# A change to a kernel

A Trainium2 kernel in raw Bass. Each change is traced through the code before it is run; then its result is given, and at the end why.

## The inputs

From the reference program:

~~~python
kernel_name = 'mk_sandwich_d1_jaxref_r8_f99f95'
~~~

The reference program's inputs, by name, type and shape:

~~~text
L0_attn_x: float32 [2, 2048, 128]
L0_attn_wq: float32 [128, 16, 8]
L0_attn_wk: float32 [128, 16, 8]
L0_attn_wv: float32 [128, 16, 8]
L0_attn_wo: float32 [128, 128]
L0_attn_omega: float32 [32, 8]
L0_attn_ln1_g: float32 [128]
L0_attn_ln1_b: float32 [128]
L0_attn_w1: float32 [128, 512]
L0_attn_b1: float32 [512]
L0_attn_w2: float32 [512, 128]
L0_attn_b2: float32 [128]
L0_attn_ln2_g: float32 [128]
L0_attn_ln2_b: float32 [128]
L0_ffn_shared_w1: float32 [512, 128]
L0_ffn_shared_w2: float32 [128, 512]
L0_ffn_experts_w1: float32 [8, 512, 128]
L0_ffn_experts_w2: float32 [8, 128, 512]
L0_ffn_gate_w: float32 [8, 128]
~~~

## The kernel

This version passes the check below. Parts that the changes do not touch are left out, as marked.

~~~python
from contextlib import ExitStack
import concourse.bass as bass
from concourse import mybir
F32 = mybir.dt.float32
F32R = mybir.dt.float32r
F16 = mybir.dt.float16
BF16 = mybir.dt.bfloat16
I32 = mybir.dt.int32
U32 = mybir.dt.uint32
ALU = mybir.AluOpType
ACT = mybir.ActivationFunctionType
AX_X = mybir.AxisListType.X
P = 128
D = 128
B, S = 2, 2048
T = 4
GW = T * P
GB = S // GW
NG = B * GB
NT = GB * T
H, K, M = 16, 8, 32
HM = H * M
CH = HM // P
HC = H // CH
KE = K + 1
VW = H * KE
FF = 512
FC = FF // P
E = 8
HID = 512
EC = HID // P
SCALE = float(K) ** -0.25
DELTA = 1e-6 * float(M) ** 0.5
EPS_IN, EPS_OUT = 1e-5, 1e-6
LN_EPS = [EPS_IN, EPS_OUT, EPS_OUT, EPS_IN, EPS_IN]
TOPK = 2
BW = 2 * P
UNROLL = 8
NBLK = -(-(TOPK * B * S // BW + E - 1) // UNROLL) * UNROLL
CAP = B * S + BW
SPARE = S * TOPK
XROWS = E * CAP + SPARE
RESULTS = TOPK * B * S
YROWS = RESULTS + E * BW + SPARE
RW = D + 4
GATE_AT, ID_AT = D, D + 1
assert NBLK * BW - RESULTS <= SPARE
def build(nc, xs, ys, sh, x, wqkv, wqkT, omT, wo, cols, rows, w1, w2, ew1T, ew2T, gwT, out):
# ... lines 49 to 51 left out
    with ExitStack() as ctx:
        def sb(name, shape, dt=F32):
            return ctx.enter_context(nc.sbuf_tensor(name, shape, dt))
        def psum(name):
            return ctx.enter_context(nc.psum_tensor(name, [P, 512], F32))
        def sem(name):
            return ctx.enter_context(nc.semaphore(name))
        X = sb("X", [P, NG, GW])
        XN = sb("XN", [P, GB, GW])
        XTH = sb("XTH", [P, 2, GW], F32R)
        XTL = sb("XTL", [P, 2, GW], F32R)
        WA = H * K * 3 + 2 * HM
        WH = sb("WH", [P, WA], F32R)
        WL = sb("WL", [P, WA], F32R)
# ... lines 66 to 84 left out
        SQ = sb("SQ", [P, 2, 2 * D])
        XFT = SQ[:].rearrange("p a d -> p (a d)")
        VX = sb("VX", [P, 3, H, KE])
        MX = sb("MX", [P, 2, 2, H])
        SS = sb("SS", [P, 2, 2, H])
        CC = sb("CC", [P, 2, 2, H])
        CHL = sb("CHL", [P, 2, 4, 2, H], F32R)
        CT = sb("CT", [64, 2, GW], F32R)
        PK = sb("PK", [P, 2, HM])
        PQT = sb("PQT", [P, GB, CH, GW])
        KVB = sb("KVB", [P, VW])
        DS = sb("DS", [P, VW])
        NB = sb("NB", [P, 2, 2, H, KE])
        RD = sb("RD", [P, 2, 2, H])
        AT = sb("AT", [P, T, H, K])
        ATX = sb("ATX", [P, 2, GW])
        ATT, X1T = ATX[:, 0, :], ATX[:, 1, :]
        MID = sb("MID", [P, 5, GW])
        R1, N1, R2 = (MID[:, i, :] for i in range(3))
        NY = [MID[:, 3, :], MID[:, 4, :]]
        HT = sb("HT", [P, FC, GW])
        XFH = sb("XFH", [P, NG, GW], F16)
        XFL = sb("XFL", [P, NG, GW], F16)
        iota8 = sb("iota8", [P, E])
        LG = sb("LG", [P, T, E])
# ... lines 110 to 112 left out
        GA = sb("GA", [P, T])
        TH = sb("TH", [P, T])
        OH = sb("OH", [P, TOPK, T, E])
        OHS = sb("OHS", [P, T, E], BF16)
        POS = sb("POS", [P, T, E])
        OHP = sb("OHP", [P, TOPK, T, E])
        SLf = sb("SLf", [P, T, TOPK])
        SLOT = sb("SLOT", [P, GB, T, TOPK], U32)
        BASE = sb("BASE", [P, E])
        IDS = sb("IDS", [P, T, TOPK])
        PL = sb("PL", [P, GB, T, TOPK, RW])
        before = sb("before", [P, P], BF16)
# ... lines 125 to 128 left out
        NK = B * S // BW
        kb = sb("kb", [P, NK])
        CNT = sb("CNT", [P, E])
        NBK = sb("NBK", [P, E])
        CE = sb("CE", [P, E])
        jb = sb("jb", [P, NBLK])
        IND, INB = (HT[:, i, 0:NBLK * E].rearrange("p (j e) -> p j e", e=E) for i in range(2))
        GTK = HT[:, 2, 0:E * NK].rearrange("p (e k) -> p e k", e=E)
        CEM = HT[:, 3, 0:E * E].rearrange("p (a e) -> p a e", a=E)
        EJ = sb("EJ", [P, NBLK])
        CSJ = sb("CSJ", [P, NBLK])
        RO = sb("RO", [P, NBLK])
        ROWf = sb("ROWf", [P, NBLK])
        ROW = sb("ROW", [P, NBLK], U32)
        EW = sb("EW", [P, NBLK], U32)
# ... lines 144 to 149 left out
        E1L = sb("E1L", [P, E + 1, HID], F16)
        E2 = sb("E2", [P, E + 1, EC, D])
        XBH, XBL = (PK[:, i, :].bitcast(F16)[:, 0:2 * BW].rearrange("p (q s) -> p q s", q=2) for i in range(2))
        st5 = sb("st5", [P, 2, T, 6])
# ... lines 154 to 157 left out
        def parts(flat, *widths):
            at = 0
            for w in widths:
                yield flat[:, at:at + w]
                at += w
# ... lines 163 to 166 left out
        XS = [v.rearrange("p (t w) -> p t w", t=2) for v in parts(pq, *[2 * RW] * UNROLL)]
        mid = MID[:].rearrange("p a f -> p (a f)")
        Y = [v.rearrange("p (t d) -> p t d", t=2) for v in parts(mid, *[2 * D] * UNROLL)]
        FIL = mid[:, 0:E * 2 * RW].rearrange("p (e a w) -> p e a w", e=E, a=2)
        YC = [mid[:, 0:2 * GW], mid[:, 2 * GW:4 * GW]]
        ST1 = ATX
        SH = [PK[:, q, :] for q in range(2)]
        AY = [HT[:, 0, :], HT[:, 1, :]]
        ACC = [HT[:, 2, :], HT[:, 3, :]]
        N5 = [XN[:, 0, :], XN[:, 1, :]]
        OUT = [XN[:, 2, :], XN[:, 3, :]]
        pT, pQKV, pPQ = psum("pT"), psum("pQKV"), psum("pPQ")
        pPK = [psum("pPK0"), psum("pPK1")]
        pF = [psum("pF0"), psum("pF1")]
        pKV = psum("pKV")
        s_x = [sem(f"x_loaded{g}") for g in range(GB)]
        s_w, s_ew1, s_w2 = sem("weights_loaded"), sem("expert_w1_loaded"), sem("expert_w2_loaded")
        s_stage = [sem(f"staged{i}") for i in range(2)]
        s_const, s_prep_p, s_prep_v = sem("pool_constants"), sem("prep_products"), sem("prep_by_dve")
# ... lines 186 to 199 left out
        s_aT, s_att, s_wo, s_r1 = sem("attn_turned"), sem("attn_copied"), sem("wo_done"), sem("res1")
        s_nT, s_x1t, s_up, s_ge, s_dn, s_r2 = (sem(n) for n in (
            "n1_turned", "x1t", "up_done", "gelu_done", "down_done", "res2"))
        s_n2g, s_y2, s_x1 = sem("n2_times_g"), sem("y_ready"), sem("x1_ready")
# ... lines 204 to 211 left out
        s_tab, s_fil, s_fill = sem("table_step"), sem("filler_rows_step"), sem("fillers_written")
        s_ssq, s_sc = sem("w1_squares_summed"), sem("scale_step")
        s_eh, s_el = sem("w1_hi"), sem("w1_lo")
        s_su, s_ss1, s_sd, s_sh = sem("shared_up"), sem("shared_silu"), sem("shared_down"), sem("shared_copied")
        s_bx = [sem(f"block_loaded{q}") for q in range(UNROLL)]
        s_bT, s_bh, s_bl, s_u, s_si, s_do, s_y = (sem(n) for n in (
# ... lines 218 to 224 left out
        NLOADS = 9
        NCONST = 34
        NPREP = 13
        def wait(eng, s, value):
            if not isinstance(value, int) or value > 0:
                eng.wait_ge(s, value)
        def tiles(buf):
            return lambda t: buf[:, t * D:(t + 1) * D]
        def row(buf, n):
            return buf[:, bass.ds(n, 1), :].rearrange("p n f -> p (n f)")
        STAGGER, STAGES = 2, 20
        def pipeline(stage):
            for step in range(STAGGER * (GB - 1) + STAGES):
                for g in range(GB):
                    if 0 <= step - STAGGER * g < STAGES:
                        stage(g, step - STAGGER * g)
        block = ctx.enter_context(nc.Block())
        @block.sync
        def _(sp):
# ... lines 244 to 256 left out
            for g in range(GB):
                sp.wait_ge(s_x[g], 16)
                sp.dma_start(X[:, GB + g, :], x_v[GB + g]).then_inc(s_x[g], 16)
            sp.dma_start(E2[:], ew2T).then_inc(s_w2, 16)
            with sp.Fori(0, B) as b:
                for g in range(GB):
                    sp.wait_ge(s_sh, b * GB + g + 1)
                    sp.dma_start(sh[bass.ds(b * GB + g, 1)].rearrange("n p f -> (n p) f"), SH[g % 2]).then_inc(s_shst[g % 2], 16)
            sp.wait_ge(s_batch, B + 1)
# ... lines 266 to 279 left out
            def load_blocks(j):
                for q in range(UNROLL):
                    row = sp.value_load(ROW[0:1, bass.ds(j * UNROLL + q, 1)], min_val=0, max_val=XROWS - BW)
                    wait(sp, s_ysc[q], j * 32)
                    sp.dma_start(XS[q], xs[bass.ds(row, BW)].rearrange("(p a) w -> p a w", a=2)).then_inc(s_bx[q], 16)
# ... lines 285 to 289 left out
            def load_results(i):
                for q in range(2):
                    wait(sp, s_ya, i * 2 + q - 1)
                    wait(sp, s_acc, i * 2 + q - 1)
                    sp.dma_start(SH[q], sh[bass.ds(i * 2 + q, 1)].rearrange("n p f -> (n p) f")).then_inc(s_shst[q], 16)
                    sp.dma_start(YC[q], ys_v[bass.ds(i * 2 + q, 1)].rearrange("n p f -> (n p) f")).then_inc(s_yc[q], 16)
# ... lines 296 to 299 left out
        def _(pool):
            eng = nc.gpsimd
            count = [0]
            def const(ins):
                count[0] += 1
                ins.then_inc(s_const, 1)
            def settle():
                pool.wait_ge(s_const, count[0])
# ... lines 308 to 324 left out
            def selector(dst, offset):
                const(eng.affine_select(out=dst[0:64].rearrange("p (h m) -> p h m", m=M),
                                        in_=sel_a[0:64].rearrange("p (h m) -> p h m", m=M),
                                        compare_op=ALU.is_equal, fill=0.0, base=-offset,
                                        pattern=[[-1, H], [0, M]], channel_multiplier=1))
            sel4 = [HT[:, i, :] for i in range(4)]
            for i in range(4):
                selector(sel4[i], i * H)
# ... lines 333 to 337 left out
            settle()
            ints = HT[:, 0, 0:E + E + NK + NBLK].bitcast(I32)
            i8, iec, ikb, ijb = parts(ints, E, E, NK, NBLK)
            ids = HT[:, 1, 0:T * TOPK].bitcast(I32)
            const(eng.iota(i8, pattern=[[1, E]], base=0, channel_multiplier=0))
            const(eng.iota(iec, pattern=[[CAP, E]], base=0, channel_multiplier=0))
# ... lines 344 to 365 left out
            def hold(s, value, at=1):
                pool.wait_ge(s, value)
                return eng.tensor_tensor(held[:, at:at + 1], halves[:, 0:1], halves[:, 1:2], ALU.add)
            roots = [0]
            def rstd(b, j, g):
                pool.wait_ge(s_mv[j], b * GB + g + 1)
                eng.tensor_tensor(ve[:, j, g, :], mv[:, j, g, :, 1], eps[:, int(LN_EPS[j] == EPS_OUT), :],
                                  ALU.add).then_inc(s_ve, 1)
                roots[0] += 1
                pool.wait_ge(s_ve, b * (5 * GB) + roots[0])
                eng.tensor_tensor(rs[:, j, g, :], ve[:, j, g, :], halves[:], ALU.pow).then_inc(s_rs[j], 1)
            def affine(b, g, s_in, src, dst, gain, bias, s_mid, s_end):
                pool.wait_ge(s_in, b * GB + g + 1)
                d, n = (v.rearrange("p (t d) -> p t d", t=T) for v in (dst, src))
                eng.tensor_tensor(d, n, gain.unsqueeze(1).to_broadcast([P, T, D]), ALU.mult).then_inc(s_mid, 1)
                pool.wait_ge(s_mid, b * GB + g + 1)
                eng.tensor_tensor(d, d, bias.unsqueeze(1).to_broadcast([P, T, D]), ALU.add).then_inc(s_end, 1)
            def scatter_rows(g):
                for t in range(T):
                    for a in range(TOPK):
                        eng.indirect_dma_start(xs, bass.IndirectOffsetOnAxis(SLOT[:, g, t, a:a + 1], 0),
                                               PL[:, g, t, a, :], None).then_inc(s_scat[g], 16)
# ... lines 388 to 419 left out
            def scatter_results(j):
                for q in range(UNROLL):
                    pool.wait_ge(s_take, j * UNROLL + q + 1)
                    hold(s_y, j * UNROLL + q + 1, at=2).then_inc(s_take, 1)
                    for t in range(2):
                        eng.indirect_dma_start(ys, bass.IndirectOffsetOnAxis(XS[q][:, t, ID_AT:ID_AT + 1].bitcast(U32), 0),
                                               Y[q][:, t, :], None).then_inc(s_ysc[q], 16)
# ... lines 427 to 429 left out
            with pool.Fori(0, NG // 2) as i:
# ... lines 431 to 435 left out
                for q in range(2):
# ... lines 437 to 440 left out
                    eng.tensor_tensor(rs5[:, q], ve5[:, q], halves[:], ALU.pow).then_inc(s_rs5, 1)
        @block.tensor
        def _(pe):
            def three(o, a, b_, stop=True):
                nc.tensor.matmul(o, a[0], b_[0], start=True, stop=False)
                nc.tensor.matmul(o, a[0], b_[1], start=False, stop=False)
                return nc.tensor.matmul(o, a[1], b_[0], start=False, stop=stop)
            def turn(bank, src):
                for t in range(T):
                    m = nc.tensor.transpose(bank[:, t * P:(t + 1) * P], src(t), ident[:])
                return m
            pe.wait_ge(s_prep_v, 2)
            for i in range(2):
                nc.tensor.matmul(pF[i][:], wqkT_s[:, i, :], omBD_f, start=True, stop=True).then_inc(s_prep_p, 1)
            pe.wait_ge(s_prep_v, NPREP)
            def turn_xn(b, g):
                pe.wait_ge(s_no[0], b * GB + g + 1)
                turn(pT, lambda t: XN[:, g, t * P:(t + 1) * P]).then_inc(s_xT, 1)
            w = lambda a, n: [v[:, a:a + n] for v in (WH, WL)]
            def xt(i):
                return [v[:, i // T % 2, i % T * P:(i % T + 1) * P] for v in (XTH, XTL)]
            def qkv_pk(b, i):
                if i % T == 0:
                    pe.wait_ge(s_xl, b * GB + i // T + 1)
                if i:
                    pe.wait_ge(s_vx, b * NT + i)
                three(pQKV[:, 0:3 * D], xt(i), w(0, 3 * D)).then_inc(s_qkv, 1)
                if i >= 2:
                    pe.wait_ge(s_ek, b * NT + i - 1)
                three(pPK[i % 2][:], xt(i), w(3 * D + HM, HM)).then_inc(s_pk, 1)
            def pq(b, i):
                if i:
                    pe.wait_ge(s_mxq, b * NT + i)
                three(pPQ[:], xt(i), w(3 * D, HM)).then_inc(s_pq, 1)
            def turn_bias(b, i):
                g, t = i // T, i % T
                if t == 2 and g + 1 < GB:
                    pe.wait_ge(s_xl, b * GB + g + 2)
                pe.wait_ge(s_cl, b * NT + i + 1)
                nc.tensor.transpose(pT[:, 0:P], CHL[:, i % 2].rearrange("p a c h -> p (a c h)").bitcast(F32),
                                    ident[:]).then_inc(s_cT, 1)
            def bias_k(b, i):
                g, t = i // T, i % T
                pe.wait_ge(s_ct, b * NT + i + 1)
                pe.wait_ge(s_mxk, b * NT + i + 1)
                nc.tensor.matmul(pPK[i % 2][:], CT[:, g % 2, t * P:(t + 1) * P], selK[:],
                                 start=False, stop=True, skip_group_check=True).then_inc(s_pkb, 1)
            def sum_kv(b, i):
                pe.wait_ge(s_ek, b * NT + i + 1)
                pe.wait_ge(s_vx, b * NT + i + 1)
                v = VX[:, i % 3].rearrange("p h k -> p (h k)")
                nc.tensor.matmul(pKV[:, 0:VW], delta[:], v, start=(i == 0), stop=False, skip_group_check=True)
                for c in range(CH):
                    w = HC * KE
                    m = nc.tensor.matmul(pKV[:, c * w:(c + 1) * w], PK[:, i % 2, c * P:(c + 1) * P],
                                         v[:, c * w:(c + 1) * w], start=False, stop=(i == NT - 1 and c == CH - 1),
                                         skip_group_check=True)
                m.then_inc(s_kv, 1)
            def features_q(b, g):
                xt = [v[:, g % 2, :] for v in (XTH, XTL)]
                for c in range(CH):
                    if g * CH + c >= 2:
                        pe.wait_ge(s_eq, b * GB * CH + g * CH + c - 1)
                    w = [v[:, 3 * D + c * P:3 * D + (c + 1) * P] for v in (WH, WL)]
                    three(pF[c % 2][:], w, xt, stop=False)
                    nc.tensor.matmul(pF[c % 2][:], selQ[:, c * P:(c + 1) * P], CT[:, g % 2, :],
                                     start=False, stop=True).then_inc(s_fm, 1)
            with pe.Fori(0, B) as b:
# ... lines 509 to 520 left out
                        sum_kv(b, i - 2)
                    if i % T == 1 and i > 1:
                        features_q(b, i // T - 1)
                    if i % T == 2 and i < NT - T:
                        turn_xn(b, i // T + 1)
                pe.wait_ge(s_kvall, b + 1)
                nc.tensor.matmul(pT[:, 0:VW], delta[:], KVB[:], start=True, stop=True).then_inc(s_ds, 1)
                pe.wait_ge(s_dsc, b + 1)
                pe.wait_ge(s_eq, (b + 1) * GB * CH)
                def stage(g, k):
                    n = b * GB + g
                    if k == 0:
                        if g:
                            pe.wait_ge(s_nb, 2 * n)
                        w = HC * KE
                        for t in range(T):
                            for c in range(CH):
                                a = (t % 2) * VW + c * w
                                m = nc.tensor.matmul(pF[t // 2][:, a:a + w], PQT[:, g, c, t * P:(t + 1) * P],
                                                     KVB[:, c * w:(c + 1) * w], start=True, stop=True)
                            if t % 2:
                                m.then_inc(s_num, 1)
                    if k == 2:
                        if g == 1:
                            pe.wait_ge(s_att, n)
                        if g >= 2:
                            pe.wait_ge(s_x1t, n - 1)
                        pe.wait_ge(s_at, 2 * n + 2)
                        turn(pT, lambda t: AT[:, t].rearrange("p h k -> p (h k)")).then_inc(s_aT, 1)
                    if k == 3:
                        if g:
                            pe.wait_ge(s_r1, n)
                        pe.wait_ge(s_att, n + 1)
                        for t in range(T):
                            m = nc.tensor.matmul(pPQ[:, t * P:(t + 1) * P], ATT[:, t * P:(t + 1) * P], wo_s[:],
                                                 start=True, stop=True)
                        m.then_inc(s_wo, 1)
                    if k == 6:
                        pe.wait_ge(s_no[1], n + 1)
                        if g + 1 < GB:
                            pe.wait_ge(s_att, n + 2)
                        else:
                            pe.wait_ge(s_x1t, n)
                        turn(pT, lambda t: N1[:, t * P:(t + 1) * P]).then_inc(s_nT, 1)
                    if k == 7:
                        pe.wait_ge(s_x1t, n + 1)
                        for c in range(FC):
                            if g * FC + c >= 2:
                                pe.wait_ge(s_ge, n * FC + c - 1)
                            nc.tensor.matmul(pPK[c % 2][:], w1_s[:, c * P:(c + 1) * P], X1T,
                                             start=True, stop=True).then_inc(s_up, 1)
                    if k == 8:
                        if g:
                            pe.wait_ge(s_r2, n)
                        pe.wait_ge(s_ge, (n + 1) * FC)
                        for t in range(T):
                            for c in range(FC):
                                m = nc.tensor.matmul(pQKV[:, t * P:(t + 1) * P], HT[:, c, t * P:(t + 1) * P],
                                                     w2_s[:, c, :], start=(c == 0), stop=False)
                            m = nc.tensor.matmul(pQKV[:, t * P:(t + 1) * P], X1T[:, t * P:(t + 1) * P], ident[:],
                                                 start=False, stop=True)
                        m.then_inc(s_dn, 1)
                    if k == 15:
                        pe.wait_ge(s_no[4], n + 1)
                        if g:
                            pe.wait_ge(s_xfl, n)
                        turn(pKV, lambda t: PL[:, g, t, 0, 0:D]).then_inc(s_fT, 1)
                    if k == 16:
                        pe.wait_ge(s_xft, n + 1)
                        pe.wait_ge(*((s_lgc, n) if g else (s_r1, (b + 1) * GB)))
                        for t in range(T):
                            m = nc.tensor.matmul(pPQ[:, t * E:(t + 1) * E], XFT[:, t * P:(t + 1) * P], gwT_s[:],
                                                 start=True, stop=True)
                        m.then_inc(s_lg, 1)
                        pe.wait_ge(s_xfl, n + 1)
                        for c in range(EC):
                            pe.wait_ge(*((s_ss1, n * EC + c - 1) if g or c >= 2 else (s_ge, (b + 1) * GB * FC)))
                            three(pPK[c % 2][:], [v[:, 0, c * P:(c + 1) * P] for v in (E1H, E1L)],
                                  [row(XFH, n), row(XFL, n)]).then_inc(s_su, 1)
                    if k == 17:
                        pe.wait_ge(*((s_sh, n) if g else (s_r2, (b + 1) * GB)))
                        pe.wait_ge(s_w2, 16)
                        pe.wait_ge(s_ss1, (n + 1) * EC)
                        for t in range(T):
                            for c in range(EC):
                                m = nc.tensor.matmul(pQKV[:, t * P:(t + 1) * P], HT[:, c, t * P:(t + 1) * P],
                                                     E2[:, 0, c, :], start=(c == 0), stop=(c == EC - 1))
                        m.then_inc(s_sd, 1)
                    if k == 18:
                        pe.wait_ge(*((s_base, n) if g else (s_x1t, (b + 1) * GB)))
                        pe.wait_ge(s_ohs, n + 1)
                        r = pT[:, 64:64 + T * E]
                        nc.tensor.matmul(r, before[:], OHS[:].rearrange("p t e -> p (t e)"), start=True, stop=False,
                                         skip_group_check=True)
                        for t in range(T - 1):
                            nc.tensor.matmul(r[:, (t + 1) * E:].rearrange("p (t e) -> p t e", e=E), ones_b[:],
                                             OHS[:, t:t + 1, :].to_broadcast([P, T - 1 - t, E]),
                                             start=False, stop=(t == T - 2), skip_group_check=True)
                        for t in range(T):
                            m = nc.tensor.matmul(pT[:, 128:128 + E], ones_b[:], OHS[:, t, :], start=(t == 0),
                                                 stop=(t == T - 1), skip_group_check=True)
                        m.then_inc(s_rt, 1)
                pipeline(stage)
            banks = [pF[0], pF[1], pPK[0], pPK[1]]
            pe.wait_ge(s_tab, 13)
            pe.wait_ge(s_el, E + 1)
            pe.wait_ge(s_slot, NG)
            pe.wait_ge(s_sh, NG)
            turned = [pT, pKV]
            outs = [pQKV, pPQ]
            def turn_block(j, q):
                k = j * UNROLL + q
                wait(pe, s_bl, k - 1)
                pe.wait_ge(s_bx[q], j * 16 + 16)
                for t in range(2):
                    m = nc.tensor.transpose(turned[q % 2][:, t * P:(t + 1) * P], XS[q][:, t, 0:D], ident[:])
                m.then_inc(s_bT, 1)
            def weights_of(j, q):
                return pe.value_load(EW[0:1, bass.ds(j * UNROLL + q, 1)], min_val=0, max_val=E)
            def up_block(j, q, ew):
                for c in range(EC):
                    o = banks[q % 2 * 2 + c // 2][:, c % 2 * BW:(c % 2 + 1) * BW]
                    w = [v[:, bass.ds(ew, 1), c * P:(c + 1) * P].rearrange("p e h -> p (e h)") for v in (E1H, E1L)]
                    m = three(o, w, [XBH[:, q % 2, :], XBL[:, q % 2, :]])
                    if c % 2:
                        m.then_inc(s_u, 1)
            def down_block(j, q, ew):
                k = j * UNROLL + q
                wait(pe, s_y, k - 1)
                pe.wait_ge(s_si, 2 * k + 2)
                h = HT[:, q % 2 * 2:q % 2 * 2 + 2, :].rearrange("p a (c s) -> p (a c) s", s=BW)
                for t in range(2):
                    for c in range(EC):
                        w = E2[:, bass.ds(ew, 1), c, :].rearrange("p e d -> p (e d)")
                        m = nc.tensor.matmul(outs[q % 2][:, t * P:(t + 1) * P], h[:, c, t * P:(t + 1) * P], w,
                                             start=(c == 0), stop=(c == EC - 1))
                m.then_inc(s_do, 1)
            def blocks(j, last):
                for q in range(UNROLL):
                    k = j * UNROLL + q
                    wait(pe, s_si, 2 * k - 2)
                    pe.wait_ge(s_bl, k + 1)
                    if q + 1 < UNROLL:
                        turn_block(j, q + 1)
                    elif not last:
                        turn_block(j + 1, 0)
                    else:
                        nc.tensor.transpose(turned[(q + 1) % 2][:, 0:P], XS[q][:, 0, 0:D], ident[:])
                    up_block(j, q, weights_of(j, q))
                    if q:
                        down_block(j, q - 1, weights_of(j, q - 1))
                    elif not isinstance(j, int) or j:
                        down_block(j - 1, UNROLL - 1, weights_of(j - 1, UNROLL - 1))
            turn_block(0, 0)
            blocks(0, False)
            with pe.Fori(1, NBLK // UNROLL - 1) as j:
                blocks(j, False)
            j = NBLK // UNROLL - 1
            blocks(j, True)
            down_block(j, UNROLL - 1, weights_of(j, UNROLL - 1))
        @block.scalar
        def _(act):
            A = nc.scalar.activation
            def squares(b, i):
                act.wait_ge(s_qkv, b * NT + i + 1)
                if i >= 2:
                    act.wait_ge(s_ss, b * NT + i - 1)
                A(SQ[:, i % 2, :], pQKV[:, 0:2 * D], ACT.Square, scale=SCALE * 0.5 ** 0.5).then_inc(s_sq, 1)
                if i >= 3:
                    act.wait_ge(s_kv, b * NT + i - 2)
                A(VX[:, i % 3, :, 0:K], pQKV[:, 2 * D:3 * D].rearrange("p (h k) -> p h k", k=K),
                  ACT.Copy).then_inc(s_vx, 1)
            def exp_k(b, i):
                g, t = i // T, i % T
                act.wait_ge(s_cT, b * NT + i + 1)
                A(CT[:, g % 2, t * P:(t + 1) * P], pT[0:64, 0:P], ACT.Copy).then_inc(s_ct, 1)
                act.wait_ge(s_pkb, b * NT + i + 1)
                if i >= 2:
                    act.wait_ge(s_kv, b * NT + i - 1)
                A(PK[:, i % 2, :], pPK[i % 2][:], ACT.Exp).then_inc(s_ek, 1)
            def exp_q(b, g):
                for c in range(CH):
                    act.wait_ge(s_fm, (b * GB + g) * CH + c + 1)
                    A(PQT[:, g, c, :], pF[c % 2][:], ACT.Exp).then_inc(s_eq, 1)
            def hi_xn(b, g):
                act.wait_ge(s_xT, b * GB + g + 1)
                A(XTH[:, g % 2, :], pT[:], ACT.Copy).then_inc(s_xh, 1)
            act.wait_ge(s_ew1, 16)
            A(E1H[:].rearrange("p e h -> p (e h)").bitcast(BF16), EW1, ACT.Square, accum_out=ssum[:]).then_inc(s_ssq, 1)
            act.wait_ge(s_const, NCONST)
            act.wait_ge(s_sc, 3)
            with act.Fori(0, B) as b:
                act.wait_ge(s_batch, b + 1)
                hi_xn(b, 0)
                for i in range(NT + 2):
                    if i < NT:
                        squares(b, i)
                    if 1 <= i <= NT:
                        exp_k(b, i - 1)
                    if i % T == 1 and i > 1:
                        exp_q(b, i // T - 1)
                    if i % T == 2 and i < NT - T:
                        hi_xn(b, i // T + 1)
                def stage(g, k):
                    n = b * GB + g
                    if k == 2:
                        if g:
                            act.wait_ge(s_wo, n)
                        act.wait_ge(s_aT, n + 1)
                        A(ATT, pT[:], ACT.Copy).then_inc(s_att, 1)
                    if k == 14:
                        act.wait_ge(s_no[4], n + 1)
                        A(PL[:, g, :, 1, 0:D], PL[:, g, :, 0, 0:D], ACT.Copy).then_inc(s_cpy, 1)
                    if k == 6:
                        if g:
                            act.wait_ge(s_dn, n)
                        act.wait_ge(s_nT, n + 1)
                        A(X1T, pT[:], ACT.Identity, scale=cols_s[:, 0:1], bias=cols_s[:, 1:2]).then_inc(s_x1t, 1)
                    if k == 7:
                        if g:
                            act.wait_ge(s_dn, n)
                        for c in range(FC):
                            act.wait_ge(s_up, n * FC + c + 1)
                            A(HT[:, c, :], pPK[c % 2][:], ACT.Gelu, bias=cols_s[:, 2 + c:3 + c]).then_inc(s_ge, 1)
                    if k == 15:
                        if g:
                            act.wait_ge(s_lg, n)
                        act.wait_ge(s_fT, n + 1)
                        A(XFT, pKV[:], ACT.Copy).then_inc(s_xft, 1)
                        A(XFH[:, bass.ds(n, 1), :].rearrange("p n f -> p (n f)"), pKV[:], ACT.Copy).then_inc(s_xfh, 1)
                    if k == 16:
                        if g:
                            act.wait_ge(s_sd, n)
                        for c in range(EC):
                            act.wait_ge(s_su, n * EC + c + 1)
                            A(HT[:, c, :], pPK[c % 2][:], ACT.Silu, scale=wunscale[:]).then_inc(s_ss1, 1)
                    if k == 18:
                        act.wait_ge(s_sd, n + 1)
                        if g >= 2:
                            act.wait_ge(s_shst[g % 2], b * (16 * GB // 2) + 16 * (g // 2))
                        A(SH[g % 2], pQKV[:], ACT.Copy).then_inc(s_sh, 1)
                    if k == 17:
                        act.wait_ge(s_gd, n + 1)
                        A(TH[:], GA[:], ACT.Tanh, scale=0.5).then_inc(s_th, 1)
                pipeline(stage)
                for q in range(2):
                    act.wait_ge(s_shst[q], b * (16 * GB // 2) + 16 * GB // 2)
            banks = [pF[0], pF[1], pPK[0], pPK[1]]
            def hi_block(j, q):
                k = j * UNROLL + q
                wait(act, s_u, 2 * k - 2)
                act.wait_ge(s_bT, k + 1)
                A(XBH[:, q % 2, :], (pT, pKV)[q % 2][:, 0:BW], ACT.Copy).then_inc(s_bh, 1)
            def blocks(j, last):
                for q in range(UNROLL):
                    k = j * UNROLL + q
                    if q + 1 < UNROLL:
                        hi_block(j, q + 1)
                    elif not last:
                        hi_block(j + 1, 0)
                    for h in range(2):
                        if h == 0:
                            wait(act, s_do, k - 1)
                        act.wait_ge(s_u, 2 * k + h + 1)
                        A(HT[:, q % 2 * 2 + h, :], banks[q % 2 * 2 + h][:], ACT.Silu, scale=wunscale[:]).then_inc(s_si, 1)
            hi_block(0, 0)
            blocks(0, False)
            with act.Fori(1, NBLK // UNROLL - 1) as j:
                blocks(j, False)
            blocks(NBLK // UNROLL - 1, True)
            def store(i):
                for q in range(2):
                    act.wait_ge(s_out, i * 2 + q + 1)
                    act.dma_start(out_v[bass.ds(i * 2 + q, 1)].rearrange("n p f -> (n p) f"), OUT[q]).then_inc(s_st[q], 16)
            with act.Fori(0, NG // 2) as i:
                store(i)
            for q in range(2):
                act.wait_ge(s_st[q], 16 * (NG // 2))
        @block.vector
        def _(dve):
            v = nc.vector
            prep = [0]
            def prepared(ins):
                prep[0] += 1
                ins.then_inc(s_prep_v, 1)
            dve.wait_ge(s_w, 16 * NLOADS)
            dve.wait_ge(s_const, NCONST)
            prepared(v.tensor_tensor(omBD, omT_s.unsqueeze(1).to_broadcast([P, H, M]),
                                     headmask[:].unsqueeze(2).to_broadcast([P, H, M]), ALU.mult))
            dve.wait_ge(s_prep_v, 1)
            prepared(v.tensor_scalar(omBD_f, omBD_f, SCALE, None, ALU.mult))
            prepared(v.tensor_copy(WH[:, 0:3 * D], W_f))
            prepared(v.tensor_copy(selQ[:], sel_b[0:64]))
            prepared(v.tensor_copy(selK[:], MID[0:64, 0, :]))
            dve.wait_ge(s_prep_v, 3)
            prepared(v.tensor_tensor(WL[:, 0:3 * D], W_f, WH[:, 0:3 * D].bitcast(F32), ALU.subtract))
            for i in range(2):
                a = slice(3 * D + i * HM, 3 * D + (i + 1) * HM)
                dve.wait_ge(s_prep_p, i + 1)
                prepared(v.tensor_copy(WH[:, a], pF[i][:]))
                dve.wait_ge(s_prep_v, prep[0])
                prepared(v.tensor_tensor(WL[:, a], pF[i][:], WH[:, a].bitcast(F32), ALU.subtract))
            prepared(v.memset(CHL[:, :, 2:4].bitcast(F32), 0.0))
            prepared(v.tensor_copy(BASE[:], ecap[:]))
            prepared(v.memset(held[:], 0.0))
            dve.wait_ge(s_ssq, 2)
            v.tensor_scalar(hexp[:], stot[:].bitcast(U32), 24, None, ALU.logical_shift_right).then_inc(s_sc, 1)
            dve.wait_ge(s_sc, 1)
            v.tensor_scalar(wscale[:].bitcast(U32), hexp[:], -float(2 ** 23), 204.0 * 2 ** 23,
                            ALU.mult, ALU.add).then_inc(s_sc, 1)
            v.tensor_scalar(wunscale[:].bitcast(U32), hexp[:], float(2 ** 23), 50.0 * 2 ** 23,
                            ALU.mult, ALU.add).then_inc(s_sc, 1)
            dve.wait_ge(s_sc, 3)
            def split(e, at):
                hi, lo = row(E1H, e), row(E1L, e)
                v.tensor_scalar(hi, at, wscale[:], None, ALU.mult).then_inc(s_eh, 1)
                dve.wait_ge(s_eh, e + 1)
                v.scalar_tensor_tensor(out=lo, in0=at, scalar=wscale[:], in1=hi, op0=ALU.mult,
                                       op1=ALU.subtract).then_inc(s_el, 1)
# ... lines 840 to 842 left out
            def hold(s, value, at=0):
                dve.wait_ge(s, value)
                v.memset(held[:, at:at + 1], 0.0)
            def stats(b, j, g, src):
                for t in range(T):
                    s = v.bn_stats(st[:, j, g, t, :], src[:, t * D:(t + 1) * D])
                s.then_inc(s_bn[j], 1)
                hold(s_bn[j], b * GB + g + 1)
                for t in range(T):
                    s = v.bn_aggr(mv[:, j, g, t, :], st[:, j, g, t, :])
                s.then_inc(s_mv[j], 1)
            def norm(b, j, g, dst, src):
                dve.wait_ge(s_rs[j], b * GB + g + 1)
                for t in range(T):
                    s = v.tensor_scalar(dst(t), src[:, t * D:(t + 1) * D],
                                        mv[:, j, g, t, 0:1], rs[:, j, g, t:t + 1], ALU.subtract, ALU.mult)
                s.then_inc(s_no[j], 1)
            def lo_xn(b, g):
                dve.wait_ge(s_xh, b * GB + g + 1)
                v.tensor_tensor(XTL[:, g % 2, :], pT[:], XTH[:, g % 2, :].bitcast(F32),
                                ALU.subtract).then_inc(s_xl, 1)
# ... lines 864 to 885 left out
            with dve.Fori(0, B) as b:
# ... lines 887 to 910 left out
                def stage(g, k):
# ... lines 912 to 929 left out
                            m = 2 * n + h + 1
                            dve.wait_ge(s_num, m)
                            nb = NB[:, h].rearrange("p t h k -> p t (h k)")
                            v.tensor_tensor(nb, pF[h][:, 0:2 * VW].rearrange("p (t w) -> p t w", t=2),
                                            DS[:].unsqueeze(1).to_broadcast([P, 2, VW]), ALU.add).then_inc(s_nb, 1)
                            dve.wait_ge(s_nb, m)
                            v.reciprocal(RD[:, h], NB[:, h, :, :, K]).then_inc(s_rd, 1)
                            dve.wait_ge(s_rd, m)
                            v.tensor_tensor(AT[:, 2 * h:2 * h + 2], NB[:, h, :, :, 0:K],
                                            RD[:, h].unsqueeze(3).to_broadcast([P, 2, H, K]), ALU.mult).then_inc(s_at, 1)
                    if k == 4:
                        if g:
                            dve.wait_ge(s_no[1], n)
                        dve.wait_ge(s_wo, n + 1)
                        v.tensor_tensor(R1, pPQ[:], XN[:, g], ALU.add).then_inc(s_r1, 1)
                        hold(s_r1, n + 1)
                        stats(b, 1, g, R1)
                    if k == 9:
                        if g:
                            dve.wait_ge(s_no[2], n)
                        dve.wait_ge(s_dn, n + 1)
                        v.tensor_tensor(R2.rearrange("p (t d) -> p t d", t=T), pQKV[:].rearrange("p (t d) -> p t d", t=T),
                                        rows_s[:, 2, :].unsqueeze(1).to_broadcast([P, T, D]), ALU.add).then_inc(s_r2, 1)
                        hold(s_r2, n + 1)
                        stats(b, 2, g, R2)
                    if k == 11:
                        hold(s_y2, n + 1, at=3)
                        stats(b, 3, g, NY[g % 2])
                    if k == 13:
                        hold(s_x1, n + 1, at=4)
                        stats(b, 4, g, row(X, n))
                    if k == 16:
                        dve.wait_ge(s_xfh, n + 1)
                        v.tensor_tensor(row(XFL, n), pKV[:], row(XFH, n), ALU.subtract).then_inc(s_xfl, 1)
                    if k == 17:
                        dve.wait_ge(s_lg, n + 1)
                        v.tensor_copy(LG[:].rearrange("p t e -> p (t e)"), pPQ[:, 0:T * E]).then_inc(s_lgc, 1)
                        hold(s_lgc, n + 1)
                        for t in range(T):
                            s = v.max(V8[:, t, :], LG[:, t, :])
                        s.then_inc(s_v8, 1)
                        hold(s_v8, n + 1)
                        for t in range(T):
                            s = v.max_index(I8[:, t, :], V8[:, t, :], LG[:, t, :])
                        s.then_inc(s_i8, 1)
                        v.tensor_tensor(GA[:], V8[:, :, 0], V8[:, :, 1], ALU.subtract).then_inc(s_gd, 1)
                        dve.wait_ge(s_i8, n + 1)
                        v.tensor_copy(I8f[:], I8[:, :, 0:TOPK]).then_inc(s_if, 1)
                        dve.wait_ge(s_if, n + 1)
                        for a in range(TOPK):
                            v.tensor_tensor(OH[:, a], iota8[:].unsqueeze(1).to_broadcast([P, T, E]),
                                            I8f[:, :, a:a + 1].to_broadcast([P, T, E]), ALU.is_equal).then_inc(s_oh, 1)
                        dve.wait_ge(s_oh, 2 * n + 2)
                        v.tensor_tensor(OHS[:], OH[:, 0], OH[:, 1], ALU.add).then_inc(s_ohs, 1)
                        v.tensor_copy(PL[:, g, :, :, ID_AT].bitcast(U32), IDS[:]).then_inc(s_pid, 1)
                        dve.wait_ge(s_pid, n + 1)
                        v.tensor_scalar(IDS[:], IDS[:], float(TOPK * GW), None, ALU.add).then_inc(s_ids, 1)
                        dve.wait_ge(s_ids, n + 1)
                    if k == 18:
                        dve.wait_ge(s_th, n + 1)
                        for a, sign in ((0, 0.5), (1, -0.5)):
                            v.tensor_scalar(PL[:, g, :, a, GATE_AT], TH[:], sign, 0.5, ALU.mult, ALU.add).then_inc(s_gt, 1)
                    if k == 19:
                        dve.wait_ge(s_rt, n + 1)
                        v.tensor_tensor(POS[:], pT[:, 64:64 + T * E].rearrange("p (t e) -> p t e", e=E),
                                        BASE[:].unsqueeze(1).to_broadcast([P, T, E]), ALU.add).then_inc(s_pos, 1)
                        dve.wait_ge(s_pos, n + 1)
                        v.tensor_tensor(BASE[:], pT[:, 128:128 + E], BASE[:], ALU.add).then_inc(s_base, 1)
                        v.tensor_tensor(OHP[:], OH[:], POS[:].unsqueeze(1).to_broadcast([P, TOPK, T, E]),
                                        ALU.mult).then_inc(s_ohp, 1)
                        dve.wait_ge(s_ohp, n + 1)
                        v.tensor_reduce(SLf[:].rearrange("p t a -> p a t"), OHP[:], AX_X, ALU.add).then_inc(s_slf, 1)
                        dve.wait_ge(s_slf, n + 1)
                        dve.wait_ge(s_gt, 2 * n + 2)
                        dve.wait_ge(s_base, n + 1)
                        v.tensor_copy(SLOT[:, g], SLf[:]).then_inc(s_slot, 1)
                pipeline(stage)
                dve.wait_ge(s_slot, (b + 1) * GB)
                dve.wait_ge(s_cpy, (b + 1) * GB)
                v.memset(held[:, 0:1], 0.0).then_inc(s_batch, 1)
            steps = [0]
            def step(ins):
                steps[0] += 1
                ins.then_inc(s_tab, 1)
            def settled():
                dve.wait_ge(s_tab, steps[0])
            step(v.tensor_copy(filslot[:], BASE[:]))
            step(v.tensor_tensor(CNT[:], BASE[:], ecap[:], ALU.subtract))
            settled()
            step(v.tensor_tensor(GTK, CNT[:].unsqueeze(2).to_broadcast([P, E, NK]),
                                 kb[:].unsqueeze(1).to_broadcast([P, E, NK]), ALU.is_gt))
            settled()
            step(v.tensor_reduce(NBK[:], GTK, AX_X, ALU.add))
            settled()
            step(v.tensor_tensor(CEM, leq[:], NBK[:].unsqueeze(1).to_broadcast([P, E, E]), ALU.mult))
            settled()
            step(v.tensor_reduce(CE[:], CEM, AX_X, ALU.add))
            settled()
            step(v.tensor_tensor(IND, jb[:].unsqueeze(2).to_broadcast([P, NBLK, E]),
                                 CE[:].unsqueeze(1).to_broadcast([P, NBLK, E]), ALU.is_ge))
            settled()
            step(v.tensor_reduce(EJ[:], IND, AX_X, ALU.add))
            step(v.tensor_tensor(INB, IND, NBK[:].unsqueeze(1).to_broadcast([P, NBLK, E]), ALU.mult))
            settled()
            step(v.tensor_reduce(CSJ[:], INB, AX_X, ALU.add))
            settled()
            v.tensor_tensor(RO[:], jb[:], CSJ[:], ALU.subtract).then_inc(s_pid, 1)
            dve.wait_ge(s_pid, NG + 1)
            v.tensor_scalar(ROWf[:], RO[:], float(BW), None, ALU.mult).then_inc(s_pid, 1)
            dve.wait_ge(s_pid, NG + 2)
            step(v.scalar_tensor_tensor(out=RO[:], in0=EJ[:], scalar=float(CAP), in1=ROWf[:], op0=ALU.mult, op1=ALU.add))
            settled()
            step(v.tensor_copy(ROW[:], RO[:]))
            step(v.tensor_scalar(EW[:], EJ[:], float(E - 1), 1.0, ALU.min, ALU.add))
            assert steps[0] == 13, steps
            with dve.Fori(0, E // 2) as i:
                for q in range(2):
                    e = i * 2 + q + 1
                    dve.wait_ge(s_stage[(q + 1) % 2], i * 16 + 16)
                    split(e, ST1[:, (q + 1) % 2, :])
            def lo_block(j, q):
                k = j * UNROLL + q
                dve.wait_ge(s_bh, k + 1)
                v.tensor_tensor(XBL[:, q % 2, :], (pT, pKV)[q % 2][:, 0:BW], XBH[:, q % 2, :],
                                ALU.subtract).then_inc(s_bl, 1)
            def result(j, q):
                wait(dve, s_ysc[q], j * 32)
                dve.wait_ge(s_do, j * UNROLL + q + 1)
                for t in range(2):
                    s = v.tensor_scalar(Y[q][:, t, :], (pQKV, pPQ)[q % 2][:, t * P:(t + 1) * P],
                                        XS[q][:, t, GATE_AT:GATE_AT + 1], None, ALU.mult)
                s.then_inc(s_y, 1)
            def blocks(j, last):
                for q in range(UNROLL):
                    if q + 1 < UNROLL:
                        lo_block(j, q + 1)
                    elif not last:
                        lo_block(j + 1, 0)
                    if q:
                        result(j, q - 1)
                    elif not isinstance(j, int) or j:
                        result(j - 1, UNROLL - 1)
            lo_block(0, 0)
            blocks(0, False)
            with dve.Fori(1, NBLK // UNROLL - 1) as j:
                blocks(j, False)
            blocks(NBLK // UNROLL - 1, True)
            result(NBLK // UNROLL - 1, UNROLL - 1)
            def finish(i):
                for q in range(2):
                    n = i * 2 + q
                    dve.wait_ge(s_ya, n + 1)
                    dve.wait_ge(s_shst[q], i * 16 + (NG // 2 + 1) * 16)
                    v.tensor_tensor(ACC[q], SH[q], AY[q], ALU.add).then_inc(s_acc, 1)
                    hold(s_acc, n + 1)
                    for t in range(T):
                        s = v.bn_stats(st5[:, q, t, :], ACC[q][:, t * D:(t + 1) * D])
                    s.then_inc(s_bn5, 1)
                    hold(s_bn5, n + 1)
# ... lines 1089 to 1104 left out
_OUTS = [((B, S, D), 'float32')]
def kernel(**inputs):
# ... lines 1107 to 1112 left out
    arrays = {
# ... lines 1114 to 1116 left out
        "omT": np.tile(f("L0_attn_omega").T, (H, 1)),
# ... lines 1118 to 1124 left out
        "ew2T": np.concatenate([f("L0_ffn_shared_w2")[None], f("L0_ffn_experts_w2")])
                  .reshape(E + 1, D, EC, P).transpose(3, 0, 2, 1),
        "gwT": f("L0_ffn_gate_w").T,
    }
    nc = bacc.Bacc("TRN2", target_bir_lowering=False, num_devices=1)
    feed, args = {}, []
    for name, a in arrays.items():
        a = np.ascontiguousarray(a)
        feed[f"in_{name}"] = a
        args.append(nc.dram_tensor(f"in_{name}", a.shape, mb.dt.from_np(a.dtype), kind="ExternalInput").ap())
    for i, (shape, dtype) in enumerate(_OUTS):
        args.append(nc.dram_tensor(f"out_{i}", shape, mb.dt.from_np(np.dtype(dtype)), kind="ExternalOutput").ap())
    xs = nc.dram_tensor("xs", (XROWS, RW), mb.dt.float32).ap()
    ys = nc.dram_tensor("ys", (YROWS, D), mb.dt.float32).ap()
    sh = nc.dram_tensor("sh", (NG, P, GW), mb.dt.float32).ap()
# ... lines 1140 to 1143 left out
~~~

## The check

Each version is built for the chip and then run in the instruction-level simulator with its race detector on. The run must end, and the outputs must be finite and agree with the reference within bounds. A version can fail by a data race, a semaphore race, a deadlock, NaN or inf, wrong values, a read of memory that it has not written, or a refusal by the build. The simulator fills memory that was never written with NaN and refuses most reads of bytes that still belong to an earlier tile. The race detector takes semaphore waits and drains, with what follows from them, as order. Queue order serves between TensorE's matmuls and transposes, except in the row-tile case below; on another engine it does not order a compute instruction's write after an earlier compute instruction's read, whatever the distance. It also counts as data races, when nothing orders them, two engines on one PSUM bank and 32-partition quadrant, reads included; two matmuls from different row tiles of one tiling mode into one bank and quadrant; and two Pool instructions in which different Q7 cores both read or both write the same 16 partitions, the cores being counted from each operand's start partition. A wait on an engine's compute instruction covers its earlier compute instructions. Most reads of SBUF or PSUM bytes last written under another tensor's name are refused, padding included.

## Change 1, to the kernel above

~~~diff
--- before.py
+++ after.py
@@ -597,15 +597,6 @@
                             pe.wait_ge(*((s_ss1, n * EC + c - 1) if g or c >= 2 else (s_ge, (b + 1) * GB * FC)))
                             three(pPK[c % 2][:], [v[:, 0, c * P:(c + 1) * P] for v in (E1H, E1L)],
                                   [row(XFH, n), row(XFL, n)]).then_inc(s_su, 1)
-                    if k == 17:
-                        pe.wait_ge(*((s_sh, n) if g else (s_r2, (b + 1) * GB)))
-                        pe.wait_ge(s_w2, 16)
-                        pe.wait_ge(s_ss1, (n + 1) * EC)
-                        for t in range(T):
-                            for c in range(EC):
-                                m = nc.tensor.matmul(pQKV[:, t * P:(t + 1) * P], HT[:, c, t * P:(t + 1) * P],
-                                                     E2[:, 0, c, :], start=(c == 0), stop=(c == EC - 1))
-                        m.then_inc(s_sd, 1)
                     if k == 18:
                         pe.wait_ge(*((s_base, n) if g else (s_x1t, (b + 1) * GB)))
                         pe.wait_ge(s_ohs, n + 1)
@@ -620,6 +611,14 @@
                             m = nc.tensor.matmul(pT[:, 128:128 + E], ones_b[:], OHS[:, t, :], start=(t == 0),
                                                  stop=(t == T - 1), skip_group_check=True)
                         m.then_inc(s_rt, 1)
+                        pe.wait_ge(*((s_sh, n) if g else (s_r2, (b + 1) * GB)))
+                        pe.wait_ge(s_w2, 16)
+                        pe.wait_ge(s_ss1, (n + 1) * EC)
+                        for t in range(T):
+                            for c in range(EC):
+                                m = nc.tensor.matmul(pQKV[:, t * P:(t + 1) * P], HT[:, c, t * P:(t + 1) * P],
+                                                     E2[:, 0, c, :], start=(c == 0), stop=(c == EC - 1))
+                        m.then_inc(s_sd, 1)
                 pipeline(stage)
             banks = [pF[0], pF[1], pPK[0], pPK[1]]
             pe.wait_ge(s_tab, 13)
@@ -754,7 +753,7 @@
                         for c in range(EC):
                             act.wait_ge(s_su, n * EC + c + 1)
                             A(HT[:, c, :], pPK[c % 2][:], ACT.Silu, scale=wunscale[:]).then_inc(s_ss1, 1)
-                    if k == 18:
+                    if k == 19:
                         act.wait_ge(s_sd, n + 1)
                         if g >= 2:
                             act.wait_ge(s_shst[g % 2], b * (16 * GB // 2) + 16 * (g // 2))
@@ -1006,6 +1005,7 @@
                 pipeline(stage)
                 dve.wait_ge(s_slot, (b + 1) * GB)
                 dve.wait_ge(s_cpy, (b + 1) * GB)
+                dve.wait_ge(s_sh, (b + 1) * GB)
                 v.memset(held[:, 0:1], 0.0).then_inc(s_batch, 1)
             steps = [0]
             def step(ins):
~~~

### Trace

1. The diff, in order:
 - PE stage k == 17 is deleted: waits on s_sh or s_r2, s_w2, s_ss1; 16 matmuls reading HT and E2[:, 0] into pQKV; increment of s_sd.
 - The same lines reappear at the end of PE k == 18, after the increment of s_rt.
 - ACT's copy of pQKV into SH[g % 2], with its s_sd and s_shst waits and s_sh increment, moves from k == 18 to k == 19.
 - DVE gains `dve.wait_ge(s_sh, (b + 1) * GB)` before the s_batch increment.

2. Schedule: GB = 2048/512 = 4, so steps run 0 to 2*3+20-1 = 25 and group g takes stage k at step k+2g. ACT's new stage for g = 3 is step 25, k = 19 < 20, so it still runs. Counts per batch stay at four s_sd and four s_sh.

3. Can the new order deadlock? First trip, b = 0, g = 0: PE at step 18 waits s_ohs >= 1 (DVE step 17, fed by s_lg from PE step 16), issues rt, then waits s_r2 >= 4 (DVE step 15), s_w2 and s_ss1 >= 4 (ACT step 16). It issues s_sd = 1 before turning to g = 1, k = 16. ACT at step 18 enters g = 1, k = 16 and waits s_sd >= 1, which PE has issued earlier in that step. PE's s_su for g = 1 needs s_xft >= 2 (ACT step 17) and s_lgc >= 1 (DVE step 17). No circle.

4. Middle trip, g = 2: PE at step 22 waits s_base >= 2 (DVE step 21), s_ohs >= 3 (DVE step 21), s_sh >= 2 and s_ss1 >= 12 (ACT step 20). The s_sh = 2 comes from ACT's g = 1 copy at step 21, which waited s_sd >= 2 from PE step 20. ACT's next item at step 21, g = 2, k = 17, waits s_gd from DVE step 21, fed by PE step 20. All producers lie earlier.

5. Last trip, g = 3: PE at step 24 waits s_sh >= 3 (ACT step 23) and raises s_sd to 4. ACT at step 25 waits s_sd >= 4 and s_shst[1] >= 16, the g = 1 store issued by SP on s_sh >= 2. Then s_sh = 4. The new DVE wait, 4 for b = 0 and 8 for b = 1, is met without any later DVE work. The SP store loop shown waits only on s_sh.

6. pQKV: can PE overwrite a bank ACT is still reading? Within a batch, the moved `s_sh, n` wait precedes the matmuls, so the previous copy has completed; g = 0 waits s_r2 for the DVE reads. At the next batch, qkv_pk with i = 0 has no s_vx wait. It waits s_xl, which follows s_xh from ACT's hi_xn, later than the SH copy on ACT; a wait on an engine's compute instruction covers its earlier compute instructions. After the loops PE waits s_sh >= NG. The Trainium skill's PSUM page makes same-bank, same-quadrant overlap an error, and each pair here is ordered.

7. HT within a batch: ACT's Silu for g >= 1 waits s_sd >= n, so PE's reads are over. Silu for g = 0 waits s_su, issued by PE after the k = 8 reads. The next batch's Gelu waits s_up, issued by PE after the last shared-down matmul.

8. HT after the batches: who now orders DVE's GTK, CEM, IND and INB writes after PE's last HT reads? Formerly s_rt followed shared-down on PE, so DVE's k = 19 wait covered it. Now s_rt comes first: `m.then_inc(s_rt, 1)` precedes those matmuls, and s_slot says nothing of them. The added s_sh >= 8 closes this: ACT's copy waited s_sd >= 8, the last matmul's increment. TensorE matmuls complete in program order per the Trainium skill's TensorE page. Without that wait, GTK over HT[:, 2] would race.

9. Other waiters on s_batch: it now comes later and implies shared-down and copy done, so it is only stronger. Part of `stage` on DVE and parts of the pool code are left out; the diff moves nothing there.

10. SH aliases PK. ACT's copy for g >= 2 still waits the earlier store; g = 0 and 1 follow the batch-end waits on s_shst, 32 then 64. exp_k and hi_block write PK after those waits. Delaying the copy by a stage crosses no PK use.

11. rt itself: s_ohs and s_base or s_x1t still guard it. Deleted waits do not touch pT: POS and BASE reads precede s_base. OHS is rewritten at DVE k = 17 of g + 1, after DVE's s_rt wait for g in that step.

12. Weighing: operands, start flags and values are unchanged. The riskiest new access pair is DVE's GTK write against the last HT reads, closed by `dve.wait_ge(s_sh, (b + 1) * GB)`. No fault was found; the forecast is a pass.

Verdict before the run: it passes the check (chance of passing: 93 in 100).

### Result

The version passed the check.

## Why change 1 passed

A near version failed with a data race:

~~~text
RaceCondition: Single-core race (core 0)
WRITE(HT) without proper synchronization with prior op READ(HT) which is PE instruction #1431, but this WRITE is only synchronized with PE instructions through #1428.
Prior Instruction I-2280 :  PE Matmult out=[dt.float32@pQKV_set:[[512, 128], [1, 128]]] in=[dt.float32@E2_set+256:[[4608, 128], [1, 128]], dt.float32@HT_set+1024:[[2048, 128], [1, 128]]] start_tensor_calc=False stop_tensor_calc=False tile_size=(128, 128) tile_position=(0, 0) 
[cut]
~~~

From that version to this one:

~~~diff
--- before.py
+++ after.py
@@ -1006,4 +1006,5 @@
                 dve.wait_ge(s_slot, (b + 1) * GB)
                 dve.wait_ge(s_cpy, (b + 1) * GB)
+                dve.wait_ge(s_sh, (b + 1) * GB)
                 v.memset(held[:, 0:1], 0.0).then_inc(s_batch, 1)
             steps = [0]
~~~

The weakest place is HT after the batch loop. Change 1 puts PE's shared-down matmuls, which read `HT[:, c, t * P:(t + 1) * P]`, after `m.then_inc(s_rt, 1)`. DVE's `dve.wait_ge(s_rt, n + 1)` therefore no longer covers them, and neither does s_slot, which follows from it. DVE then writes HT through GTK (`HT[:, 2, ...]`), CEM, IND and INB.

The added `dve.wait_ge(s_sh, (b + 1) * GB)` restores the order. s_sh is raised by ACT's copy of pQKV, which waited `s_sd, n + 1`, the increment on the last of those matmuls.

The near version lacks only this line. Its message names a WRITE(HT) against the read by PE instruction #1431, a matmul from HT and E2 into pQKV, with the writer synchronized only through #1428. The writer is cut from the message; likely it is DVE's GTK write, since the prior read is at `HT_set+1024`, the third chunk of 512, which is `HT[:, 2]`.

The deciding rule, from the check's statement and the message, is that a write needs a wait covering the earlier read on another engine. In the kernel before the change, shared-down preceded rt on PE, so the s_rt wait covered it.

On a chip. No chip run of this version is shown, and a pass in the simulator leaves that open.

The trace in hindsight. The forecast was right. Step 8 decided it: it names GTK over `HT[:, 2]` as the race that would appear without the added wait, and the near version's message fits that. The recount holds: s_sh and s_sd reach 4 per batch, 8 after two; group 3 runs stage 19 at step 25; the s_shst waits at batch end are 32 and 64. Steps 9 and 10 rest partly on left-out pool, SP and DVE lines; the pass settles for the simulator that no deadlock or race arises there. It also settles the doubts of steps 3 to 6 about deadlock and pQKV in the simulator.

To carry over. When matmuls are moved behind another instruction's semaphore increment on TensorE, list every later writer of their operands that relied on that increment, and check that a new wait reaches the moved matmuls' own completion.
